# A change to a kernel

A Trainium2 kernel in raw Bass. Each change is traced through the code before it is run; then its result is given, and at the end why.

## The inputs

From the reference program:

~~~python
kernel_name = 'mk_decoder_preln_d1_seqx_r4_b2ba00'
~~~

The reference program's inputs, by name, type and shape:

~~~text
x: float32 [8, 256, 512]
ctx_2048: float32 [8, 256, 512]
mask_Bx1x2048_fk1: float32 [8, 1, 512]
L0_attn_Wq: float32 [2048, 512]
L0_attn_Wk: float32 [2048, 512]
L0_attn_Wv: float32 [2048, 512]
L0_attn_Wg: float32 [2048, 512]
L0_attn_Wo: float32 [512, 2048]
L0_attn_Ws1: float32 [16, 512]
L0_attn_Ws2: float32 [1024, 16]
L0_attn_bs2: float32 [1024]
L0_attn_g_norm_weight: float32 [128]
L0_xattn_Wq: float32 [256, 256]
L0_xattn_bq: float32 [256]
L0_xattn_Wk: float32 [256, 256]
L0_xattn_bk: float32 [256]
L0_xattn_Wv: float32 [256, 256]
L0_xattn_bv: float32 [256]
L0_ffn_weight1: bfloat16 [1408, 512]
L0_ffn_weight2: bfloat16 [1408, 512]
L0_ffn_weight3: bfloat16 [512, 1408]
~~~

## The kernel

This version passes the check below. Parts that the changes do not touch are left out, as marked.

~~~python
from contextlib import ExitStack
import numpy as np
import concourse.bass as bass
from concourse import mybir
F32 = mybir.dt.float32
F32R = mybir.dt.float32r
BF16 = mybir.dt.bfloat16
ALU = mybir.AluOpType
ACT = mybir.ActivationFunctionType
AX_X = mybir.AxisListType.X
B, T, D = 8, 256, 512
N_TOK = B * T
H, DK, M = 16, 128, 64
RANK = 16
P = 128
# ... lines 16 to 19 left out
UT = 512
UNITS = HT // UT
HTILES = HT // P
EPS = 1e-5
CLAMP = 32.0
# ... lines 25 to 39 left out
STRIPS = 96 + RANK + 1
PREPS = {0: 0, 1: 1, 16: 2, 17: 3}
ALL_GROUPS = HALVES * GROUPS
ALL_UNITS = UNITS * ALL_GROUPS
# ... lines 44 to 62 left out
def after(eng, sem, value):
    if not (isinstance(value, int) and value <= 0):
        eng.wait_ge(sem, value)
# ... lines 66 to 70 left out
    def sb(self, name, shape, dt=F32):
        return self.enter_context(self.nc.sbuf_tensor(f"{self.tag}_{name}", shape, dt))
# ... lines 73 to 88 left out
def fill_part(dma, tile, w, e, seg, halves, sem):
    z = slice(64 * e + 16 * seg, 64 * e + 16 * seg + 16)
# ... lines 91 to 122 left out
        return V.tensor_tensor(neg, neg, pos, ALU.add)
    return V.tensor_tensor(by_block(w), by_block(neg), of_part(deq), ALU.mult)
def self_attention(nc, signals, x_in, wqk, wvg, wo, gnorm, ws1, ws2, tables, masks, ident_in, x1_out,
                   nf4_in, scaler_dram, deq_dram, nf4_out,
                   big, xs, ctx_in, mask_in, wq, wk, bqk, rows_dram):
    with Scope(nc, "a") as s:
        sb, banks = s.sb, s.banks
        acc = sb("acc", [P, HTILES, D])
        xh, xl = (big[:, i * C * HT:(i + 1) * C * HT].rearrange("p (c t) -> p c t", c=C) for i in range(2))
        stats = sb("stats", [P, 2, 6])
        mv = sb("mv", [P, HTILES, 2])
        vare = sb("vare", [P, HTILES])
        rstd = sb("rstd", [P, HTILES])
        half_neg = sb("half_neg", [P, 8])
        qk_raw, vg_raw = sb("qk_raw", [P, C, 512]), sb("vg_raw", [P, C, 512])
        wo_raw = sb("wo_raw", [P, 2, D])
        wqk_h, wqk_l = sb("wqk_h", [P, C, 512], F32R), sb("wqk_l", [P, C, 512], F32R)
        wvg_h, wvg_l = sb("wvg_h", [P, C, 512], F32R), sb("wvg_l", [P, C, 512], F32R)
        wo_h, wo_l = sb("wo_h", [P, 2, D], F32R), sb("wo_l", [P, 2, D], F32R)
        gn = sb("gn", [P, 1])
        ws1r = sb("ws1r", [P, C, RANK])
        ws1_h, ws1_l = sb("ws1_h", [P, C, RANK], F32R), sb("ws1_l", [P, C, RANK], F32R)
        ws2x = sb("ws2x", [STRIPS, 2 * M])
        s1x = sb("s1x", [STRIPS, UNITS, P])
        rope = sb("rope", [P, 2, 256])
        mask = sb("mask", [P, 2, 384])
        tri = sb("tri", [P, 2, P])
        ident = sb("ident", [P, P])
        rm = sb("rm", [P, 2, 2, UT])
# ... lines 152 to 159 stand in the diff
        okmax, oksum, okeps = sb("okmax", [P, 8]), sb("oksum", [P, 8]), sb("okeps", [P, 8])
        qvT = sb("qvT", [P, UT])
        sq = sb("sq", [P, 8, P], BF16)
        okT = sb("okT", [P, UT])
        ms, mse, ors = sb("ms", [P, 8]), sb("mse", [P, 8]), sb("ors", [P, 8])
        ogf = sb("ogf", [P, 2, UT])
        ogh, ogl = sb("ogh", [P, 2, UT], F32R), sb("ogl", [P, 2, UT], F32R)
        wt = sb("wt", [P, UNITS, PART], BF16)
        neg, pos = sb("neg", [P, PART], BF16), sb("pos", [P, PART], BF16)
        lev = sb("lev", [P, 2, PART], BF16)
        inv, deq = sb("inv", [P, 3 * BPP]), sb("deq", [P, 3 * BPP], BF16)
        part_sum, mean = sb("part_sum", [P, 3]), sb("mean", [P, 3], BF16)
        qf, qi, smax = sb("qf", [SBP, 3, 2], BF16), sb("qi", [SBP, 3, 2]), sb("smax", [SBP, 3, 2])
        bqk_t = sb("bqk", [P, 4])
        xproj, xmask = qk_raw[:, 0:2, :].rearrange("p w (c n) -> p w c n", c=2), qk_raw[:, 2, :]
        xfull, xhi, xlo = vg_raw, wqk_h, wqk_l
# ... lines 176 to 182 stand in the diff
            cols = xs[0:SBP, tile // 2, 256 * (tile % 2):256 * (tile % 2) + (384 if dt == F32 else 192)]
            cols = cols if dt == F32 else cols.bitcast(BF16)
            return cols.rearrange("p (i a n) -> p i a n", i=3, a=2)
        listed, centred, coded, nearest, rebuilt = small(0, F32), small(2, BF16), small(3, BF16), small(4, F32), small(6, BF16)
        levels, edges = code_book()
        pj = banks("pj", 2)
        mid = banks("mid", 4)
        ps, paw, pok = mid[:, 0:1, :], mid[:, 1:3, :], mid[:, 3:4, :]
        po = banks("po", 2)
        (const_in, x_loaded, acc_in, ws2_in, qk_in, vg_in, wo_in, qk_split, vg_split, wo_split, qk_hi, vg_hi, wo_hi,
         stats_done, var_eps, rstd_done, xn_done, xn_trans, xh_done, xl_done,
         ws1_hi, ws1_done, s1_ready, s1_copied, filled,
# ... lines 195 to 201 stand in the diff
         x_first, ident_in_done, const_late, m_in, rows_a, rows_b, rows_out, cross_in, next_in, cross_w,
         cp_ready, cp_done, chi_done, clo_done, stack_0, wt_0, wt_1, nf4_step, nf4_stored) = signals.sems(
            "const_in x_loaded acc_in ws2_in qk_in vg_in wo_in qk_split vg_split wo_split qk_hi vg_hi wo_hi "
            "stats_done var_eps rstd_done xn_done xn_trans xh_done xl_done "
            "ws1_hi ws1_done s1_ready s1_copied filled "
# ... lines 207 to 213 stand in the diff
            "x_first ident_in_done const_late m_in rows_a rows_b rows_out cross_in next_in cross_w "
            "cp_ready cp_done chi_done clo_done stack_0 wt_0 wt_1 nf4_step nf4_stored")
        part_in = (wt_0, wt_1)
        raw_in = (raw_0, raw_1)
        SCALE_STEPS = 11
        LAST = ALL_UNITS - 1
        def began(n, k):
            return not isinstance(n, int) or n >= k
        def row_tiles(k):
            return min(4 * k, 18)
        def prepared(n):
            return isinstance(n, int) and n + 1 in PREPS
        def final(n):
            return isinstance(n, int) and n == LAST
        def last_group(g):
            return isinstance(g, int) and g == ALL_GROUPS - 1
        def scaled(n):
            return isinstance(n, int) and n in PREPS
        def units(fori, unit, core, between=lambda half: None):
            for half in range(HALVES):
                n, g = UNITS * GROUPS * half, GROUPS * half
                unit(n, g, 0, None)
                unit(n + 1, g, 1, None)
                unit(n + 2, g + 1, 0, None)
                between(half)
                with fori(g + 1, g + GROUPS - 1) as i:
                    unit(UNITS * i + 1, i, 1, 4 * half + 3)
                    unit(UNITS * i + 2, i + 1, 0, 4 * half + 3)
                unit(n + 15, g + 7, 1, None)
            core(LAST, 1)
        block = s.enter_context(nc.Block())
        @block.sync
        def _(sp):
# ... lines 247 to 261 left out
            def load_ws2(g, w):
                after(sp, s_ready, 4 * UNITS * g)
                for r in range(0, P, 32):
                    sp.dma_start(ws2x[r:r + RANK + 1, :], ws2[bass.ds(w, 1)].rearrange("g r n -> r (g n)")).then_inc(ws2_in, 16)
# ... lines 266 to 386 left out
        def _(act):
            def high_x(k):
                for tt in range(4):
                    t0 = UT * (k % 2) + P * tt
                    act.wait_ge(xn_trans, 4 * k + tt + 1)
                    nc.scalar.activation(xh[:, :, t0:t0 + P], pj[:, tt % 2, :].rearrange("p (c t) -> p c t", c=C),
                                         ACT.Copy).then_inc(xh_done, 1)
            def high_qk(g):
                act.wait_ge(qk_in, 16 * (g + 1))
                after(act, qk_ready, 4 * UNITS * g)
                nc.scalar.activation(wqk_h[:], qk_raw[:], ACT.Copy).then_inc(qk_hi, 1)
            def high_vg(g):
                act.wait_ge(vg_in, 16 * (g + 1))
                after(act, vg_ready, 4 * UNITS * g)
                nc.scalar.activation(wvg_h[:], vg_raw[:], ACT.Copy).then_inc(vg_hi, 1)
            def high_wo(g):
                if isinstance(g, int) and g == 0:
                    act.wait_ge(const_late, 48)
                act.wait_ge(wo_in, 16 * (g + 1))
                after(act, y_ready, 4 * UNITS * g)
                nc.scalar.activation(wo_h[:], wo_raw[:], ACT.Copy, scale=gn[:, 0:1]).then_inc(wo_hi, 1)
                act.wait_ge(wo_hi, 2 * g + 1)
                nc.scalar.activation(wo_raw[:], wo_raw[:], ACT.Copy, scale=gn[:, 0:1]).then_inc(wo_hi, 1)
            def cross_high(j):
                act.wait_ge(cp_done, j + 1)
                act.wait_ge(qk_ready, 4 * ALL_UNITS)
                nc.scalar.activation(xhi[:, j, :], xfull[:, j, :], ACT.Copy).then_inc(chi_done, 1)
            def gate(n, p, tt):
                if isinstance(n, int) and n == 0 and tt == 0:
                    act.wait_ge(rows_out, 16 * 11)
                act.wait_ge(vg_ready, 4 * n + tt + 1)
                if began(n, 2):
                    act.wait_ge(ogT_ready, 2 * n - 2)
                nc.scalar.activation(v[:, p, tt, :], pj[:, tt % 2, 0:256], ACT.Copy).then_inc(v_done, 1)
                nc.scalar.activation(gs[:, p, tt, :], pj[:, tt % 2, 256:512], ACT.Tanh, scale=0.5).then_inc(g_tanh, 1)
            def turned_ok(m):
                act.wait_ge(okT_ready, 8 * m + 8)
                after(act, ok_ready, m)
                nc.scalar.activation(okT[:], pok[:, 0, :], ACT.Copy).then_inc(okT_done, 1)
# ... lines 426 to 435 stand in the diff
            def squares(m):
                after(act, ms_eps, m)
                for b in range(2):
                    act.wait_ge(o_ready, 2 * m + b + 1)
                    for i in range(4):
                        nc.scalar.activation(sq[:, 4 * b + i, :], po[:, b, i * P:(i + 1) * P], ACT.Square,
                                             accum_out=ms[:, 4 * b + i:4 * b + i + 1]).then_inc(squared, 1)
            def high_out(l):
                for h in range(2):
                    act.wait_ge(ogT_ready, 2 * l + h + 1)
                    after(act, y_ready, 4 * l)
                    nc.scalar.activation(ogh[:, h, :], po[:, h, :], ACT.Copy).then_inc(ogh_done, 1)
                    after(act, ogl_done, 2 * l)
                    nc.scalar.activation(ogf[:, h, :], po[:, h, :], ACT.Copy).then_inc(ogf_done, 1)
            def unit(n, g, p, k0):
                m, l = n - 1, n - 2
                if began(n, 2):
                    high_out(l)
                if p == 0:
                    high_vg(g)
                act.wait_ge(clipped, n + 1)
                nc.scalar.activation(es[:, p], es[:, p], ACT.Exp).then_inc(es_done, 1)
# ... lines 458 to 464 stand in the diff
                gate(n, p, 0)
                if began(n, 1):
                    squares(m)
                if p == 1:
                    high_wo(g)
                gate(n, p, 1)
                gate(n, p, 2)
                gate(n, p, 3)
                if prepared(n):
                    high_x(PREPS[n + 1])
            def core(m, pm):
                high_out(m - 1)
                turned_ok(m)
                cross_high(0)
# ... lines 479 to 485 stand in the diff
                high_out(m)
            act.dma_start(m8, mask_in).then_inc(m_in, 16)
            act.dma_start(ident[:], ident_in).then_inc(ident_in_done, 16)
            act.dma_start(ws1r[:], ws1).then_inc(const_in, 16)
            act.dma_start(rope[:], tables).then_inc(const_in, 16)
            act.dma_start(tri[:], masks[:, 1, 0:256].rearrange("p (a b) -> p a b", a=2)).then_inc(const_late, 16)
            act.dma_start(mask[:], masks[:, 0:2, :]).then_inc(const_late, 16)
            act.dma_start(gn[:], gnorm).then_inc(const_late, 16)
            act.wait_ge(const_in, 32)
            nc.scalar.activation(ws1_h[:], ws1r[:], ACT.Copy).then_inc(ws1_hi, 1)
            high_x(0)
            high_qk(0)
            units(act.Fori, unit, core)
        @block.gpsimd
        def _(pool):
            def inverse_roots(k):
                for tt in range(4 if k < 4 else 2):
                    i = 4 * (k % 2) + tt
                    pool.wait_ge(var_eps, row_tiles(k) + tt + 1)
                    nc.gpsimd.tensor_tensor(rstd[:, i:i + 1], vare[:, i:i + 1], half_neg[:, 0:1], ALU.pow).then_inc(rstd_done, 1)
            def rope_add(n, j):
                dst = (qr, kr)[j]
                pool.wait_ge(roped_m, 4 * n + 2 * j + 2)
                after(pool, a_ready, 4 * n)
                nc.gpsimd.tensor_tensor(dst[:, 0, :], rm[:, 0, 0], rm[:, 1, 1], ALU.subtract).then_inc(roped, 1)
                nc.gpsimd.tensor_tensor(dst[:, 1, :], rm[:, 1, 0], rm[:, 0, 1], ALU.add).then_inc(roped, 1)
            def low_qk(g):
                pool.wait_ge(qk_hi, g + 1)
                nc.gpsimd.tensor_tensor(wqk_l[:], qk_raw[:], wqk_h[:].bitcast(F32), ALU.subtract).then_inc(qk_split, 1)
# ... lines 515 to 520 left out
            def below_max(m):
                if isinstance(m, int) and m == 0:
                    pool.wait_ge(rows_out, 16 * 11)
                pool.wait_ge(ok_max, m + 1)
                after(pool, prob_enz, m)
                after(pool, prob_sum, m)
                nc.gpsimd.tensor_tensor(prob[:].rearrange("p t h m -> p (t h) m"), okn[:].rearrange("p t h m -> p (t h) m"),
                                        okmax[:].rearrange("p (a o) -> p a o", o=1).to_broadcast([P, 8, M]),
                                        ALU.subtract).then_inc(ok_sub, 1)
            def scaled(m, pm):
                pool.wait_ge(prob_exp, m + 1)
                nc.gpsimd.tensor_tensor(okn[:].rearrange("p t h m -> p t (h m)"), prob[:].rearrange("p t h m -> p t (h m)"),
                                        enz[:, pm], ALU.mult).then_inc(prob_enz, 1)
# ... lines 534 to 540 left out
            def unit(n, g, p, k0):
                m = n - 1
                if began(n, 2):
# ... lines 544 to 546 left out
                if began(n, 1):
# ... lines 548 to 557 left out
                if began(n, 1):
# ... lines 559 to 576 left out
            nc.gpsimd.memset(s1x[:], 1.0).then_inc(filled, 1)
# ... lines 578 to 584 left out
        def _(dve):
# ... lines 586 to 608 left out
                    dve.wait_ge(next_in, 16)
                elif k:
                    dve.wait_ge(x_loaded, 16 * k + 16)
                for tt in range(4 if k < 4 else 2):
                    if k == 0 and tt in (0, 2):
                        dve.wait_ge((x_first, x_loaded)[tt // 2], 16)
                    i, seen = 4 * (k % 2) + tt, 2 * (row_tiles(k) + tt)
                    nc.vector.bn_stats(stats[:, tt % 2, :], xs[:, tt, :]).then_inc(stats_done, 1)
                    dve.wait_ge(stats_done, seen + 1)
                    nc.vector.bn_aggr(mv[:, i, :], stats[:, tt % 2, :]).then_inc(stats_done, 1)
                    dve.wait_ge(stats_done, seen + 2)
                    nc.vector.tensor_scalar(vare[:, i:i + 1], mv[:, i, 1:2], EPS, None, ALU.add).then_inc(var_eps, 1)
            def normalised(k):
                for tt in range(4 if k < 4 else 2):
                    i = 4 * (k % 2) + tt
                    dve.wait_ge(rstd_done, row_tiles(k) + tt + 1)
                    nc.vector.tensor_scalar(xs[:, tt, :], xs[:, tt, :], mv[:, i, 0:1], rstd[:, i:i + 1],
                                            ALU.subtract, ALU.mult).then_inc(xn_done, 1)
            def low_x(k):
                for tt in range(4):
                    t0 = UT * (k % 2) + P * tt
                    dve.wait_ge(xh_done, 4 * k + tt + 1)
                    nc.vector.tensor_tensor(xl[:, :, t0:t0 + P], pj[:, tt % 2, :].rearrange("p (c t) -> p c t", c=C),
                                            xh[:, :, t0:t0 + P].bitcast(F32), ALU.subtract).then_inc(xl_done, 1)
            def scores_in(k):
                p = k % 2
                dve.wait_ge(s1_ready, k + 1)
                dve.wait_ge(filled, 2)
                for tt in range(4):
                    nc.vector.tensor_copy(s1x[32 * tt:32 * tt + RANK, p, :], ps[0:RANK, 0, tt * P:(tt + 1) * P]).then_inc(s1_copied, 1)
# ... lines 639 to 646 stand in the diff
                if j == 0:
                    after(dve, roped, 4 * n)
                if j == 2:
                    dve.wait_ge(roped, 4 * n + 2)
                turned = rm[:, j % 2].rearrange("p s (b t) -> p s b t", b=2)
                pb = pj[:, j % 2, :].rearrange("p (s b t) -> p s b t", s=1, b=2).to_broadcast([P, 2, 2, 256])
                table = rope[:].rearrange("p s (b t) -> p s b t", b=1).to_broadcast([P, 2, 2, 256])
                nc.vector.tensor_tensor(turned, pb, table, ALU.mult).then_inc(roped_m, 1)
            def inverse_sums(n, p):
                dve.wait_ge(cum_ready, n + 1)
                if began(n, 2):
                    dve.wait_ge(prob_enz, n - 1)
                nc.vector.reciprocal(enz[:, p], ps[:, 0, :].rearrange("p (t m) -> p t m", t=4)).then_inc(enz_done, 1)
            def take_cross(j):
                if j == 0:
                    dve.wait_ge(cross_w, 64)
                    dve.wait_ge(vg_split, ALL_GROUPS)
                dve.wait_ge(cp_ready, j + 1)
                nc.vector.scalar_tensor_tensor(xfull[:, j, :], pj[:, j % 2, :], bqk_t[:, j:j + 1], xmask,
                                               ALU.add, ALU.mult).then_inc(cp_done, 1)
            def a_evac(n, i):
                if isinstance(n, int) and n == 0 and i == 0:
                    dve.wait_ge(rows_out, 16 * 11)
                dve.wait_ge(a_ready, 4 * n + i + 1)
                after(dve, o_ready, 2 * n)
                nc.vector.tensor_tensor(aw[:, i, :], paw[:, i % 2, 0:384], mask[:, 0, :], ALU.mult).then_inc(a_masked, 1)
            def ok_chain(m, pm):
                dve.wait_ge(ok_ready, m + 1)
                dve.wait_ge(enz_done, m + 1)
                after(dve, qvT_ready, m)
                nc.vector.tensor_tensor(okn[:].rearrange("p t h m -> p t (h m)"),
                                        pok[:, 0, :].rearrange("p (t m) -> p t m", t=4), enz[:, pm],
                                        ALU.mult).then_inc(ok_scaled, 1)
                dve.wait_ge(ok_scaled, m + 1)
                nc.vector.reduce_max(okmax[:], okn[:].rearrange("p t h m -> p (t h) m"), AX_X).then_inc(ok_max, 1)
            def ok_sum(m):
                dve.wait_ge(prob_exp, m + 1)
                nc.vector.reduce_sum(oksum[:], prob[:].rearrange("p t h m -> p (t h) m"), AX_X).then_inc(prob_sum, 1)
# ... lines 685 to 691 left out
            def w2_evac(m, i):
                dve.wait_ge(w2_ready, 4 * m + i + 1)
                nc.vector.tensor_tensor(aw[:, i, :], paw[:, i % 2, 0:384], mask[:, 1, :], ALU.mult).then_inc(w2_masked, 1)
# ... lines 695 to 761 left out
            def unit(n, g, p, k0):
                m, pm, l = n - 1, 1 - p, n - 2
                if isinstance(n, int) and n in (2, UNITS * GROUPS + 2):
# ... lines 765 to 770 left out
                if began(n, 2):
                    add_out(l, p, (0, 1))
                nf4(n, p, k0, 0)
                if began(n, 1):
                    ok_chain(m, pm)
                rotate(n, 1)
                if began(n, 1):
                    ok_sum(m)
                if began(n, 2):
                    add_out(l, p, (2, 3))
                if began(n, 1):
# ... lines 782 to 789 left out
                if isinstance(n, int) and n < 2:
                    scalers((3 * n, 3 * n + 1))
                rotate(n, 3)
                if isinstance(n, int) and n == 2:
                    rebuilt_scalers()
                if began(n, 1):
# ... lines 796 to 799 left out
                if began(n, 1):
                    w2_evac(m, 2)
                    w2_evac(m, 3)
                if isinstance(n, int) and n < 2:
                    scalers((3 * n + 2,))
                inverse_sums(n, p)
                if began(n, 1):
# ... lines 807 to 809 left out
                if began(n, 1):
# ... lines 811 to 819 left out
                if isinstance(n, int) and n == 1:
# ... lines 821 to 855 left out
        def _(pe):
            mm = nc.tensor.matmul
            def transposes_x(k, n, tiles):
                for tt in tiles:
                    pe.wait_ge(xn_done, 4 * k + tt + 1)
                    if tt < 2:
                        after(pe, gs_done, 4 * (n - 1) + 3 + tt)
                    else:
                        pe.wait_ge(xl_done, 4 * k + tt - 1)
                    for c in range(C):
                        last = nc.tensor.transpose(pj[:, tt % 2, c * P:(c + 1) * P], xs[:, tt, c * P:(c + 1) * P], ident[:])
                    last.then_inc(xn_trans, 1)
            def project_s1(k, n):
                pe.wait_ge(xl_done, 4 * k + 4)
                pe.wait_ge(ws1_done, 1)
                after(pe, enz_done, n)
                t0, i = UT * (k % 2), 0
                for wa, xa in ((ws1_h, xh), (ws1_l, xh), (ws1_h, xl)):
                    for c in range(C):
                        last = mm(ps[0:RANK, 0, :], wa[:, c, :], xa[:, c, t0:t0 + UT], start=i == 0, stop=i == 11)
                        i += 1
                last.then_inc(s1_ready, 1)
            def project_s(n, g, p):
                if isinstance(n, int) and n in PREPS:
                    pe.wait_ge(s1_copied, 4 * PREPS[n] + 4)
                pe.wait_ge(ws2_in, 64 * (g + 1))
                after(pe, enz_done, n)
                after(pe, a_masked, 4 * n)
                if began(n, 2):
# ... lines 885 to 901 stand in the diff
                    pe.wait_ge(qk_split, g + 1)
                if j < 2:
                    if isinstance(n, int) and n in PREPS:
                        pe.wait_ge(xl_done, 4 * PREPS[n] + 3 + j)
                    else:
                        pe.wait_ge(gs_done, 4 * (n - 1) + 3 + j)
                else:
                    pe.wait_ge(roped_m, 4 * n + j - 1)
                k = 0
                for wa, xa in ((wqk_h, xh), (wqk_l, xh), (wqk_h, xl)):
                    for c in range(C):
                        last = mm(pj[:, j % 2, :], wa[:, c, j * P:(j + 1) * P], xa[:, c, p * UT:(p + 1) * UT],
                                  start=k == 0, stop=k == 11)
                        k += 1
                last.then_inc(qk_ready, 1)
            def project_vg(n, g, p, tt):
                if tt == 0:
                    pe.wait_ge(vg_split, g + 1)
                if tt < 2:
                    pe.wait_ge(roped_m, 4 * n + 3 + tt)
                else:
                    pe.wait_ge(gs_done, 4 * n + tt - 1)
                t0 = p * UT + tt * P
                k = 0
                for xa, wa in ((xh, wvg_h), (xh, wvg_l), (xl, wvg_h)):
                    for c in range(C):
                        last = mm(pj[:, tt % 2, :], xa[:, c, t0:t0 + P], wa[:, c, :], start=k == 0, stop=k == 11)
                        k += 1
                last.then_inc(vg_ready, 1)
            def scores(n, b):
# ... lines 932 to 935 left out
                    pe.wait_ge(a_masked, 4 * n + 2)
                t0 = b * 256
                for col, k0, q0, width in ((0, t0, t0, 256), (256, t0 + P, t0 + P, P)):
                    for half in range(2):
                        for h in range(2):
                            z = slice(64 * h, 64 * h + 64)
                            last = mm(paw[:, h, col:col + width], kr[z, half, k0:k0 + P], qr[z, half, q0:q0 + width],
                                      start=half == 0, stop=half == 1)
                            if col and half:
                                last.then_inc(a_ready, 1)
            def causal(out, lhs, right, b):
                mm(out(0), lhs[:, 0:P], right(2 * b), start=True, stop=True)
                mm(out(1), lhs[:, P:2 * P], right(2 * b), start=True, stop=False)
                return mm(out(1), lhs[:, 2 * P:3 * P], right(2 * b + 1), start=False, stop=True)
            def ok(m, pm):
                after(pe, qvT_done, m)
                if not isinstance(m, int) or m < LAST:
                    pe.wait_ge(clipped, m + 2)
                for b in range(2):
                    for lhs, cols, out in ((2 * b, slice(0, 2 * P), 0), (2 * b + 1, slice(2 * P, 3 * P), P)):
                        for h in range(2):
                            i = 2 * b + h
                            pe.wait_ge(a_masked, 4 * m + i + 1)
                            width = cols.stop - cols.start
                            last = mm(pok[h * M:(h + 1) * M, 0, 2 * b * P + out:2 * b * P + out + width],
                                      es[:, pm, lhs, h * M:(h + 1) * M], aw[:, i, cols], start=out == 0, stop=out > 0)
                            last.then_inc(okT_ready, 1)
            def transposes_ok(m):
                pe.wait_ge(okT_done, m + 1)
# ... lines 965 to 996 stand in the diff
                pe.wait_ge(added, 4)
                mm(po[:, 0, 0:3], tri[:, 1, :], part_sum[:], start=True, stop=True).then_inc(summed, 1)
            def outputs(m, pm, b):
                if isinstance(m, int) and m == 1:
                    pe.wait_ge(scale_step, 1)
                after(pe, added, 4 * m)
                if b == 0:
                    pe.wait_ge(v_done, 4 * m + 4)
                for h in range(2):
                    i = 2 * b + h
                    pe.wait_ge(w2_masked, 4 * m + i + 1)
                    last = causal(lambda t: po[:, b, (2 * t + h) * P:(2 * t + h + 1) * P],
                                  aw[:, i, :], lambda t: v[:, pm, t, h * P:(h + 1) * P], b)
                last.then_inc(o_ready, 1)
            def out_transposes(m, pm):
                pe.wait_ge(og_done, 8 * m + 8)
                for h in range(2):
                    for tt in range(4):
                        last = nc.tensor.transpose(po[:, h, tt * P:(tt + 1) * P], gs[:, pm, tt, h * P:(h + 1) * P], ident[:])
                    last.then_inc(ogT_ready, 1)
            def project_out(l, g, tiles):
                pe.wait_ge(wo_split, g + 1)
                for tt in tiles:
                    if tt == 0:
                        pe.wait_ge(ogl_done, 2 * l + 2)
                    if tt >= 2:
                        pe.wait_ge(added, 4 * l + tt - 1)
                    k = 0
                    for h in range(2):
                        for oa, wa in ((ogh, wo_h), (ogh, wo_l), (ogl, wo_h)):
                            last = mm(po[:, tt % 2, :], oa[:, h, tt * P:(tt + 1) * P], wa[:, h, :], start=k == 0, stop=k == 5)
                            k += 1
                    last.then_inc(y_ready, 1)
            def unit(n, g, p, k0):
                m, pm, l = n - 1, 1 - p, n - 2
                if not scaled(n):
                    project_s(n, g, p)
                project_qk(n, g, p, 0)
                if scaled(n):
                    project_s(n, g, p)
                if began(n, 1):
                    ok(m, pm)
                if began(n, 2):
                    project_out(l, g - 1, (0, 1))
                if began(n, 1):
                    transposes_ok(m)
# ... lines 1043 to 1050 stand in the diff
                if isinstance(n, int) and n == 2:
# ... lines 1052 to 1063 stand in the diff
                    outputs(m, pm, 1)
                scores(n, 0)
                project_vg(n, g, p, 1)
                scores(n, 1)
                project_vg(n, g, p, 2)
                project_vg(n, g, p, 3)
                if prepared(n):
                    transposes_x(PREPS[n + 1], n + 1, (0, 1))
                if began(n, 1):
                    out_transposes(m, pm)
                if prepared(n):
                    transposes_x(PREPS[n + 1], n + 1, (2, 3))
                    project_s1(PREPS[n + 1], n + 1)
            def project_cross(j):
                if j == 0:
                    pe.wait_ge(cross_w, 64)
                    pe.wait_ge(xn_done, 18)
                if j < 2:
                    pe.wait_ge(gs_done, 4 * LAST + 3 + j)
                else:
                    pe.wait_ge(cp_done, j - 1)
                for c in range(2):
                    last = mm(pj[:, j % 2, :], xproj[:, j // 2, c, (j % 2) * P:(j % 2 + 1) * P], xs[:, 2 * (j // 2) + c, :],
                              start=c == 0, stop=c == 1)
                last.then_inc(cp_ready, 1)
            def core(m, pm):
                project_cross(0)
                project_cross(1)
                ok(m, pm)
                project_out(m - 1, ALL_GROUPS - 1, (0, 1))
                transposes_ok(m)
# ... lines 1095 to 1104 stand in the diff
                project_out(m, ALL_GROUPS - 1, range(4))
            pe.wait_ge(ident_in_done, 16)
            transposes_x(0, 0, range(4))
            project_s1(0, 0)
            units(pe.Fori, unit, core)
def cross_attention(nc, signals, spent, x1_in, ctx_in, mask_in, mask_cols, wq, wk, wv, bqk, bv, ident_in,
                    rows_dram, max_dram, x2_out, third, bv_t, w_raw, w_flat, big, xs):
    with Scope(nc, "x") as s:
        sb, banks = s.sb, s.banks
        Q0, K0 = stack_views(big)
        Q = [Q0, sb("Q1", [P, XH // 2, 512], F32R), third[0]]
        K = [K0, sb("K1", [P, XH // 2, 512], F32R), third[1]]
        xt = sb("xt", [P, 4, 2, 512])
        mb = sb("mb", [P, 4, 512])
        mc = sb("mc", [P, B, 4])
        xn, cx = xs[:, 0:2, :], xs[:, 2:4, :]
        stats, mv, carry = sb("stats", [P, 2, 6]), sb("mv", [P, 2, 2]), sb("carry", [P, 1])
        vare, rstd, half_neg = sb("vare", [P, 2]), sb("rstd", [P, 2]), sb("half_neg", [P, 2])
        wq_t, wk_t, wv_t = sb("wq", [P, 2, 256]), sb("wk", [P, 2, 256]), sb("wv", [P, 2, 256])
        bqk_t = sb("bqk", [P, 4])
        ident = sb("ident", [P, P])
        hi, lo = sb("hi", [P, 4, 512], F32R), sb("lo", [P, 4, 512], F32R)
        full = lo[:].bitcast(F32)
        vb = sb("vb", [P, 2, 256])
        vx = sb("vx", [P, 3, 4, XH, XD, 2])
        E = sb("E", [P, ESLOTS, 512])
        raw = sb("raw", [P, 2, 512])
        sums, att = sb("sums", [P, 2, 512]), sb("att", [P, 2, 512])
        mx = sb("mx", [P, 2, P])
        mT = sb("mT", [16, P], F32R)
        pd, pm, pa, pp = banks("pd", 3), banks("pm", 3), banks("pa"), banks("pp")
# ... lines 1136 to 1166 left out
        def _(sp):
# ... lines 1168 to 1188 left out
            def rows(u):
# ... lines 1190 to 1208 left out
            rows(0)
# ... lines 1210 to 1214 left out
            for t in range(QUADS):
                b = t // 4
                for q in range(4):
# ... lines 1218 to 1221 left out
                    if q == 1 and t + 1 < QUADS:
                        rows(t + 1)
# ... lines 1224 to 1243 left out
        def _(act):
            def high(b, j):
                act.wait_ge(pp_done, projected(b, j) + 1)
                nc.scalar.activation(hi[:, j, :], full[:, j, :], ACT.Copy).then_inc(hi_done, 1)
# ... lines 1248 to 1251 left out
            def take_weighted(u):
# ... lines 1253 to 1255 left out
                nc.scalar.activation(raw[:, u % 2, :], pa[:, 0, :], ACT.Copy).then_inc(raw_done, 1)
            for dst, src in ((ident, ident_in), (wq_t, wq), (wk_t, wk), (bqk_t, bqk)):
# ... lines 1258 to 1432 left out
        def _(pe):
            mm = nc.tensor.matmul
            def bank(b, j):
                return (pp, pa)[j % 2] if b < 2 else pp
            def project(b, j):
# ... lines 1438 to 1443 left out
                if j < 4:
                    w, src = ((wq_t, xn), (wk_t, cx))[j // 2]
                    for c in range(2):
                        last = mm(dst[:, 0, :], w[:, c, (j % 2) * P:(j % 2 + 1) * P], src[:, c, :], start=c == 0, stop=c == 1)
                else:
                    for k in range(2):
                        q = 2 * (j - 4) + k
                        for c in range(2):
                            last = mm(dst[:, 0, k * 256:(k + 1) * 256], cx[:, c, q * P:(q + 1) * P], wv_t[:, c, :],
                                      start=c == 0, stop=c == 1)
                last.then_inc(pp_ready, 1)
            def row_scores(u, q, i):
# ... lines 1456 to 1460 left out
                z = slice(64 * e, 64 * e + STACK_K - 1)
                mm(pm[:, k % 3, :], Q[b % 3][z, hp, q * P:(q + 1) * P], K[b % 3][z, hp, :], start=True, stop=True).then_inc(pm_ready, 1)
            def turn_max(u):
                k = turned_slot(u)
                pe.wait_ge(pm_done, max(k - 2, maxima_slot(u, 3, 3) + 1))
                nc.tensor.transpose(pm[:, k % 3, 0:P], mx[:, u % 2, :], ident[:]).then_inc(pm_ready, 1)
            def dot(t, q, i):
# ... lines 1468 to 1472 left out
                z = slice(64 * e, 64 * e + STACK_K)
                mm(pd[:, n % 3, :], K[b % 3][z, hp, q * P:(q + 1) * P], Q[b % 3][z, hp, :], start=True, stop=True).then_inc(dot_ready, 1)
            def weighted(t, q):
# ... lines 1476 to 1483 left out
                for i in range(4):
                    k = 16 * t + 4 * q + i
                    pe.wait_ge(exp_done, k + 1)
                    last = mm(pa[32 * i:32 * i + 32, 0, :], vx[:, b % 3, q, head(t, i)].rearrange("p d k -> p (d k)"),
# ... lines 1488 to 1522 left out
def feed_forward(nc, signals, spent, x2_in, raw, big, ident_in, identb_in, out):
    G = N_TOK // 512
    with Scope(nc, "f") as s:
        sb, banks = s.sb, s.banks
# ... lines 1527 to 1529 left out
        identb, ident = sb("identb", [P, P], BF16), sb("ident", [P, P])
# ... lines 1531 to 1598 left out
        def _(act):
            act.dma_start(ident[:], ident_in).then_inc(ident_done, 16)
            def take(i, r):
                act.wait_ge(w12_ready, 2 * r + i + 1)
                nc.scalar.activation((w1, w2)[i][:, :, r * P:(r + 1) * P], spread(turned(i, r)), ACT.Copy).then_inc(taken_act, 1)
            def take_w3(r):
                act.wait_ge(w3_ready, r + 1)
                nc.scalar.activation(w3[:, r, :].rearrange("p (d q) -> p q d", q=4), spread(po[:, r % 2, 0:256].bitcast(BF16)),
                                     ACT.Copy).then_inc(w3_taken, 1)
            def high(g, tt):
                act.wait_ge(t_ready, 4 * g + tt + 1)
                nc.scalar.activation(xh[:, :, tt * P:(tt + 1) * P], pt[:, tt % 2, :].rearrange("p (c t) -> p c t", c=C),
                                     ACT.Copy).then_inc(xh_done, 1)
            def step(g, more):
                for f in range(FT + 1):
# ... lines 1614 to 1621 left out
                    if f >= 1:
# ... lines 1623 to 1625 left out
                        nc.scalar.activation(hh[:, f - 1, :], hf[:, (f - 1) % 2, :], ACT.Copy).then_inc(hh_done, 1)
                        if isinstance(g, int) and g == 0:
# ... lines 1628 to 1643 left out
        def _(dve):
            V = nc.vector
            def norm_stats(g):
                first = isinstance(g, int) and g == 0
# ... lines 1648 to 1725 left out
        def _(pe):
            mm = nc.tensor.matmul
            pe.wait_ge(const_in, 16)
            def transpose_x(g, tt):
# ... lines 1730 to 1734 left out
                for c in range(C):
                    last = nc.tensor.transpose(pt[:, tt % 2, c * P:(c + 1) * P], xn[:, tt % 2, c * P:(c + 1) * P], ident[:])
# ... lines 1737 to 1762 left out
            def step(g, more):
                pe.wait_ge(xl_done, 4 * g + 4)
                for f in range(FT):
                    n = FT * g + f
                    for w, bank, ready, freed in ((w1, pa, a_ready, sil_done), (w2, pb, b_ready, hf_done)):
# ... lines 1768 to 1771 left out
                        for k, x in enumerate((xh, xl)):
                            for c in range(C):
                                last = mm(bank[:, f % 2, :], w[:, c, f * P:(f + 1) * P], x[:, c, :],
                                          start=k + c == 0, stop=k * C + c == 2 * C - 1)
                        last.then_inc(ready, 1)
                    if isinstance(g, int) and g == 0:
                        turn_w3(f)
                if isinstance(g, int) and g == 0:
# ... lines 1780 to 1783 left out
                for tt in range(4):
# ... lines 1785 to 1789 left out
                    for k, h in enumerate((hh, hl)):
                        for f in range(FT):
                            last = mm(po[:, tt % 2, :], h[:, f, tt * P:(tt + 1) * P], w3[:, f, :],
# ... lines 1793 to 1805 left out
def decoder(nc, a, out):
    x1 = nc.dram_tensor("x1_scratch", [B, 2, P, D], F32).ap()
    x2 = nc.dram_tensor("x2_scratch", [B, 2, P, D], F32).ap()
    rows = nc.dram_tensor("rows_scratch", [B, 11, 512], F32).ap()
# ... lines 1810 to 1813 left out
    with Scope(nc, "sx") as of_cross, Scope(nc, "sa") as of_self, Scope(nc, "q") as shared, Scope(nc, "w") as kept:
        big = shared.sb("big", [P, 2 * C * HT], F32R)
        xs = shared.sb("xs", [P, 4, D])
        self_attention(nc, of_self, a["x"], a["wqk"], a["wvg"], a["wo"], a["gnorm"], a["ws1"], a["ws2"],
                       a["tables"], a["masks"], a["ident"],
                       x1.rearrange("(h b) t p d -> h p (b t) d", h=HALVES), a["w"], scalers, rebuilt, weights,
                       big, xs, a["ctx"], a["mask"], a["wq"], a["wk"], a["bqk"], rows)
# ... lines 1821 to 1824 left out
        cross_attention(nc, of_cross, of_self.used, x1, a["ctx"], a["mask"], a["maskc"], a["wq"], a["wk"], a["wv"], a["bqk"], a["bv"],
                        a["ident"], rows, maxima, x2, third, bv_t, w_raw, weights, big, xs)
        of_self.close()
        of_ffn = kept.enter_context(Scope(nc, "sf"))
        feed_forward(nc, of_ffn, of_cross.used, x2.rearrange("(g b) t p d -> g (b t) p d", b=2), w_raw, big, a["ident"], a["identb"],
                     out.rearrange("(g b) (t p) d -> g (b t) p d", b=2, p=P))
def lay_out(i):
# ... lines 1832 to 1843 left out
    tri = np.triu(np.ones((P, P), np.float32))
    causal = np.concatenate([tri, np.ones((P, P), np.float32), tri], axis=1)
    return {
# ... lines 1847 to 1851 left out
        "ws1": c(i["L0_attn_Ws1"].reshape(RANK, C, P).transpose(2, 1, 0)),
        "ws2": c(np.concatenate([i["L0_attn_Ws2"].reshape(GROUPS, 2 * M, RANK).transpose(0, 2, 1),
# ... lines 1854 to 1867 left out
        "ident": np.eye(P, dtype=np.float32),
# ... lines 1869 to 1880 left out
~~~

## The check

Each version is built for the chip and then run in the instruction-level simulator with its race detector on. The run must end, and the outputs must be finite and agree with the reference within bounds. A version can fail by a data race, a semaphore race, a deadlock, NaN or inf, wrong values, a read of memory that it has not written, or a refusal by the build. The simulator fills memory that was never written with NaN and refuses most reads of bytes that still belong to an earlier tile. The race detector takes semaphore waits and drains, with what follows from them, as order. Queue order serves between TensorE's matmuls and transposes, except in the row-tile case below; on another engine it does not order a compute instruction's write after an earlier compute instruction's read, whatever the distance. It also counts as data races, when nothing orders them, two engines on one PSUM bank and 32-partition quadrant, reads included; two matmuls from different row tiles of one tiling mode into one bank and quadrant; and two Pool instructions in which different Q7 cores both read or both write the same 16 partitions, the cores being counted from each operand's start partition. A wait on an engine's compute instruction covers its earlier compute instructions. Most reads of SBUF or PSUM bytes last written under another tensor's name are refused, padding included.

## Change 1, to the kernel above

~~~diff
--- before.py
+++ after.py
@@ -152,8 +152,7 @@
         qr, kr = sb("qr", [P, 2, UT]), sb("kr", [P, 2, UT])
         v = sb("v", [P, 2, 4, 256])
         gs = sb("gs", [P, 2, 4, 256])
-        es, enz = sb("es", [P, 2, 4, P]), sb("enz", [P, 2, 4, P])
-        esT = sb("esT", [P, UT])
+        es, enz = sb("es", [P, 2, 4, 2 * P]), sb("enz", [P, 2, 4, P])
         aw = sb("aw", [P, 4, 384])
         okn = sb("okn", [P, 4, 2, M])
         prob = sb("prob", [P, 4, 2, M])
@@ -176,7 +175,7 @@
         Q0, K0 = stack_views(big)
         lines = [t[0:B].rearrange(how)[:, 512 * i:512 * i + 512]
                  for t, how, n in ((gs, "p a t n -> p (a t n)", 4), (v, "p a t n -> p (a t n)", 4), (aw, "p a n -> p (a n)", 3),
-                                   (prob, "p t h m -> p (t h m)", 1), (qvT, "p n -> p n", 1), (esT, "p n -> p n", 1)) for i in range(n)]
+                                   (prob, "p t h m -> p (t h m)", 1), (qvT, "p n -> p n", 1), (es, "p a t n -> p (a t n)", 1)) for i in range(n)]
         m8, ra, rb = lines[0:3]
         mq, mk = lines[3:8], lines[8:14]
         def small(tile, dt):
@@ -195,7 +194,7 @@
          s_ready, clipped, es_done, cum_ready, enz_done,
          qk_ready, roped_m, roped, vg_ready, v_done, g_tanh, gs_done,
          a_ready, a_masked, okT_ready, okT_done, ok_ready, ok_scaled, ok_max, ok_sub, prob_exp, prob_sum, eps_done,
-         prob_enz, qvT_ready, qvT_done, esT_ready, esT_done,
+         prob_enz, qvT_ready, qvT_done,
          w2_ready, w2_masked, o_ready, squared, ms_eps, ors_done, og_done,
          ogT_ready, ogf_done, ogh_done, ogl_done, y_ready, added, out_done,
          raw_0, raw_1, scaler_done, part_done, summed, inv_done, scale_step, flat_out, flat_in, deq_out, deq_loaded,
@@ -207,7 +206,7 @@
             "s_ready clipped es_done cum_ready enz_done "
             "qk_ready roped_m roped vg_ready v_done g_tanh gs_done "
             "a_ready a_masked okT_ready okT_done ok_ready ok_scaled ok_max ok_sub prob_exp prob_sum eps_done "
-            "prob_enz qvT_ready qvT_done esT_ready esT_done "
+            "prob_enz qvT_ready qvT_done "
             "w2_ready w2_masked o_ready squared ms_eps ors_done og_done "
             "ogT_ready ogf_done ogh_done ogl_done y_ready added out_done "
             "raw_0 raw_1 scaler_done part_done summed inv_done scale_step flat_out flat_in deq_out deq_loaded "
@@ -426,10 +425,6 @@
             def exponent(m):
                 act.wait_ge(ok_sub, m + 1)
                 nc.scalar.activation(prob[:], prob[:], ACT.Exp).then_inc(prob_exp, 1)
-            def turned_es(m):
-                act.wait_ge(esT_ready, m + 1)
-                after(act, w2_ready, 4 * m)
-                nc.scalar.activation(esT[:], ps[:, 0, :], ACT.Copy).then_inc(esT_done, 1)
             def turned_qv(m):
                 act.wait_ge(qvT_ready, m + 1)
                 nc.scalar.activation(qvT[:], pok[:, 0, :], ACT.Copy).then_inc(qvT_done, 1)
@@ -458,7 +453,6 @@
                 if began(n, 1):
                     turned_ok(m)
                     exponent(m)
-                    turned_es(m)
                     turned_qv(m)
                 if p == 1 and not last_group(g):
                     high_qk(g + 1)
@@ -479,7 +473,6 @@
                 cross_high(1)
                 exponent(m)
                 cross_high(2)
-                turned_es(m)
                 cross_high(3)
                 turned_qv(m)
                 squares(m)
@@ -639,8 +632,8 @@
             def clip(n, p):
                 dve.wait_ge(s_ready, 4 * n + 4)
                 if began(n, 2):
-                    dve.wait_ge(esT_ready, n - 1)
-                nc.vector.tensor_scalar(es[:, p], mid[:, :, 0:P], CLAMP, -CLAMP,
+                    dve.wait_ge(w2_ready, 4 * (n - 1))
+                nc.vector.tensor_scalar(es[:, p], mid[:, :, 0:2 * P], CLAMP, -CLAMP,
                                         ALU.min, ALU.max).then_inc(clipped, 1)
             def rotate(n, j):
                 dve.wait_ge(qk_ready, 4 * n + j + 1)
@@ -885,17 +878,19 @@
                     pe.wait_ge(qvT_done, n - 1)
                 for tt in range(4):
                     rows = slice(32 * tt, 32 * tt + RANK + 1)
-                    mm(mid[:, tt, 0:P], s1x[rows, p, :], ws2x[rows, :], start=True, stop=True).then_inc(s_ready, 1)
+                    mm(mid[:, tt, 0:P], s1x[rows, p, :], ws2x[rows, :], start=True, stop=True)
+                for tt in range(4):
+                    rows = slice(32 * tt, 32 * tt + RANK + 1)
+                    mm(mid[:, tt, P:2 * P], ws2x[rows, :], s1x[rows, p, :], start=True, stop=True).then_inc(s_ready, 1)
             def cumsum(n, p):
                 if isinstance(n, int) and n == 0:
                     pe.wait_ge(const_late, 48)
                 pe.wait_ge(es_done, n + 1)
-                after(pe, esT_done, n)
                 for b in range(2):
                     c0, c1 = 2 * b * P, (2 * b + 1) * P
-                    mm(ps[:, 0, c0:c0 + P], tri[:, 0, :], es[:, p, 2 * b, :], start=True, stop=True)
-                    mm(ps[:, 0, c1:c1 + P], tri[:, 1, :], es[:, p, 2 * b, :], start=True, stop=False)
-                    last = mm(ps[:, 0, c1:c1 + P], tri[:, 0, :], es[:, p, 2 * b + 1, :], start=False, stop=True)
+                    mm(ps[:, 0, c0:c0 + P], tri[:, 0, :], es[:, p, 2 * b, 0:P], start=True, stop=True)
+                    mm(ps[:, 0, c1:c1 + P], tri[:, 1, :], es[:, p, 2 * b, 0:P], start=True, stop=False)
+                    last = mm(ps[:, 0, c1:c1 + P], tri[:, 0, :], es[:, p, 2 * b + 1, 0:P], start=False, stop=True)
                 last.then_inc(cum_ready, 1)
             def project_qk(n, g, p, j):
                 if j == 0:
@@ -965,32 +960,23 @@
                 for tt in range(4):
                     last = nc.tensor.transpose(pok[:, 0, tt * P:(tt + 1) * P], okT[:, tt * P:(tt + 1) * P], ident[:])
                 last.then_inc(ok_ready, 1)
-            def transposes_es(m, pm):
-                if isinstance(m, int) and m == LAST:
-                    pe.wait_ge(enz_done, m + 1)
-                else:
-                    pe.wait_ge(clipped, m + 2)
-                for tt in range(4):
-                    last = nc.tensor.transpose(ps[:, 0, tt * P:(tt + 1) * P], es[:, pm, tt, :], ident[:])
-                last.then_inc(esT_ready, 1)
             def transposes_qv(m):
                 pe.wait_ge(prob_enz, m + 1)
                 for tt in range(4):
                     last = nc.tensor.transpose(pok[:, 0, tt * P:(tt + 1) * P],
                                                okn[:, tt].rearrange("p h m -> p (h m)"), ident[:])
                 last.then_inc(qvT_ready, 1)
-            def weights2(m, i):
+            def weights2(m, pm, i):
                 b, h = i // 2, i % 2
                 if i == 0:
-                    pe.wait_ge(esT_done, m + 1)
                     pe.wait_ge(qvT_done, m + 1)
                 if i < 2:
                     pe.wait_ge(a_masked, 4 * m + 3 + i)
                 else:
                     pe.wait_ge(w2_masked, 4 * m + i - 1)
                 t0, r = b * 256, slice(h * M, (h + 1) * M)
-                mm(paw[:, i % 2, 0:256], esT[r, t0:t0 + P], qvT[r, t0:t0 + 256], start=True, stop=True)
-                mm(paw[:, i % 2, 256:384], esT[r, t0 + P:t0 + 256], qvT[r, t0 + P:t0 + 256],
+                mm(paw[:, i % 2, 0:256], es[r, pm, 2 * b, P:2 * P], qvT[r, t0:t0 + 256], start=True, stop=True)
+                mm(paw[:, i % 2, 256:384], es[r, pm, 2 * b + 1, P:2 * P], qvT[r, t0 + P:t0 + 256],
                    start=True, stop=True).then_inc(w2_ready, 1)
             def sum_scalers():
                 pe.wait_ge(part_done, 1)
@@ -1043,8 +1029,6 @@
                 project_qk(n, g, p, 1)
                 if began(n, 2):
                     project_out(l, g - 1, (2, 3))
-                if began(n, 1):
-                    transposes_es(m, pm)
                 project_qk(n, g, p, 2)
                 if began(n, 1):
                     transposes_qv(m)
@@ -1052,12 +1036,12 @@
                     sum_scalers()
                 project_qk(n, g, p, 3)
                 if began(n, 1):
-                    weights2(m, 0)
-                    weights2(m, 1)
+                    weights2(m, pm, 0)
+                    weights2(m, pm, 1)
                 project_vg(n, g, p, 0)
                 if began(n, 1):
-                    weights2(m, 2)
-                    weights2(m, 3)
+                    weights2(m, pm, 2)
+                    weights2(m, pm, 3)
                 cumsum(n, p)
                 if began(n, 1):
                     outputs(m, pm, 0)
@@ -1095,10 +1079,9 @@
                 project_cross(2)
                 project_out(m - 1, ALL_GROUPS - 1, (2, 3))
                 project_cross(3)
-                transposes_es(m, pm)
                 transposes_qv(m)
                 for i in range(4):
-                    weights2(m, i)
+                    weights2(m, pm, i)
                 outputs(m, pm, 0)
                 outputs(m, pm, 1)
                 out_transposes(m, pm)
~~~

### Trace

Step 1. The hunks, in order.
- Allocation: `es` goes from [P,2,4,P] to [P,2,4,2P] and `esT` goes. Per partition, 4096 + 2048 B become 8192 B, a growth of 2 KiB.
- `lines`: the fourteenth staging line moves from `esT` to the first 512 elements of `es[0:B]`.
- Semaphore tuple and name string: `esT_ready` and `esT_done` leave both.
- ACT: `turned_es` and its two calls go.
- DVE `clip`: the guard becomes `w2_ready >= 4*(n-1)`; it reads 256 columns of each of four `mid` banks.
- PE `project_s`: a second set of four matmuls writes `mid[:, tt, P:2P]`; `s_ready` moves to that set.
- `cumsum`: the `esT_done` wait goes; operands are sliced 0:P.
- `transposes_es` goes; `weights2` takes `pm` and reads `es[r, pm, .., P:2P]`.
- `unit` and `core`: call sites follow.

Step 2. Do the new matmuls give the old transpose? `mm(mid[:, tt, P:2 * P], ws2x[rows, :], s1x[rows, p, :])` has a stationary of 17 x 128 and a moving operand of 17 x 128, so the output is (head, m) by token. That equals the transpose of `mid[:, tt, 0:P]`. Clamp and Exp are elementwise, so `es[.., P:2P]` holds what `esT` held for that tile. With b=1, `esT[r, 256:384]` becomes tile 2b=2 and `esT[r, 384:512]` tile 3; these match. `qvT[r]` and `es[r]` both start at partition 0 or 64. Operands are legal: SBUF in, PSUM out, 256 fp32 columns used in one bank.

Step 3. Bank and row tiles in `project_s`: tile tt sits at rows 32*tt and writes bank tt in both loops. Bank 2, for example, is written only by row tile 64 here. Different row tiles never share a bank within the set. The second `start=True` clears the written-bits of the bank but not the data, and nothing accumulates there, so columns 0:P survive.

Step 4. Does `s_ready` still mean everything is done? It rises four per unit, on the last four matmuls. At n=0 `clip` waits for 4, at n=5 for 24. PE matmuls complete in program order per the Trainium skill's TensorE page, so the first loop is covered as well. `load_ws2` waits `4*UNITS*g`, an unchanged count.

Step 5. Are the wider columns of `mid` free? Bank 0 was last read by `inverse_sums(n-1)`, covered by `after(pe, enz_done, n)`. Banks 1 and 2 were last read by `a_evac(n-1)`, covered by `a_masked 4n`. Bank 3 was last read by `turned_qv(n-2)`, covered by `qvT_done n-1`. `cumsum(n)` overwrites bank 0 after `es_done n+1`, which ACT raises only after `clipped n+1`; with no transposes in that bank, the removed `esT_done` wait has nothing left to protect.

Step 6. Can `clip(n)` overwrite `es[:, p]` while unit n-2 is still in use? Its readers on PE are `cumsum(n-2)`, `ok(n-2)` and `weights2(n-2)`, the last raising `w2_ready` to 4*(n-1). For n=2 the wait is 4, exactly unit 0's four. The wait covers earlier PE instructions. No cycle: `weights2(n-2)` is issued in PE unit n-1, before `scores(n-1)`, and its evacuation belongs to DVE unit n-1.

Step 7. Is `weights2(m)` ordered after the Exp that made its stationary? `cumsum(m)` on the same PE waited `es_done m+1` one unit earlier. In `core`, `cumsum(LAST)` ran in the last unit. Ordered.

Step 8. The staging line. The list has 4 + 4 + 3 + 1 + 1 + 1 = 14 lines; `mq` is 3:8 and `mk` is 8:14, eleven together, which agrees with the eleven rows behind `rows_out, 16 * 11`. So the last `mk` line is now `es[0:8, 0, 0:2, :]`: parity 0, tiles 0 and 1, partitions 0 to 7. Who first overwrites each staging tensor, and is that after `rows_out`?
- `gs`, `v`: ACT `gate(0, p, 0)` waits `rows_out`.
- `aw`: DVE `a_evac(0, 0)` waits `rows_out`.
- `prob`: Pool `below_max(0)` waits `rows_out`.
- `qvT`: ACT `turned_qv(0)` in unit 1 follows `gate(0, ..)` on that queue.
- Old `esT`: ACT `turned_es(0)` in unit 1 likewise followed that gate.
- New `es`: DVE `clip(0, 0)` writes `es[:, 0]` in unit 0. Its only waits are `dve.wait_ge(s_ready, 4 * n + 4)`, as `began(0, 2)` is false.

Step 9. Could one of the existing `rows_out` waits precede `clip(0, 0)` all the same? ACT's gate stands after `act.wait_ge(clipped, n + 1)` and the Exp in `unit`, so it comes after the clip. DVE's `a_evac(0, 0)` waits `a_ready`, which comes from `scores(0, 0)`, issued after `cumsum(0)`, which waits `es_done 1`, hence after the clip. Pool's wait is in unit 1's work. All three printed guards therefore lie downstream of the clip. The chain ahead of it, `s_ready` from `project_s(0)`, rests on `ws2_in` and `s1_copied`; neither depends on the printed row output. ACT's Exp also writes `es[:, 0]` before the gate.

Step 10. Consequence: `clip(0, 0)` and the Exp write `es[0:8, 0, 0:2, :]` while the row's producer may still be filling that line and the outgoing DMA to `rows_dram` may still be reading it. The outgoing DMA's read against this DVE write needs a semaphore wait that covers it; the DMA page of the Trainium skill says the full increment is what shows the transfer over. The lines that fill and send the rows, and the DVE preamble, are left out; the printed guards stand only at later first writers.

Step 11. Remaining places. The tuple and name string drop the same two names at the same position. Other `es` users slice 0:P or `h*M:(h+1)*M`, inside the first half. The SBUF total cannot be formed; growth is small.

Step 12. Weighing: the arithmetic, PSUM reuse and steady-state `es` reuse hold. The aliasing of the last mask row onto `es` moves its first overwrite from unit 1, behind the gate, to unit 0, ahead of every printed `rows_out` wait. The forecast is a data race between `clip(0, 0)` and the row staging or its DMA. Wrong mask rows would be the value-level effect.

Verdict before the run: it fails with a data race (chance of passing: 6 in 100).

### Result

The version failed with a data race.

~~~text
RaceCondition: Single-core race (core 0)
WRITE(a_es) without proper synchronization with prior op READ(a_es) that updates sa_rows_out to 176, but this WRITE only waited on sa_rows_out >= 0. The prior op is SDMA packets on HWDGE queue of SP (qSPDynamicHW) engines 0,1,2,3,4,5,6,7 (#20 on engine 0).
Prior Instruction I-73 :  SP DMACopy out=[dt.float32@rows_scratch_set+5120:[[5632, 8], [1, 512]]] in=[dt.float32@a_es_set:[[2048, 8], [1, 512]]] queue=qSPDynamicHW mode=Copy oob_is_err=True cce_op=AluOpType.bypass single_packet=False ant_dge_precooked=True  update:S[sa_rows_out]+=16
Current Instruction I-2450 : DVE TensorScalarPtr wait:S[sa_s_ready]>=4 out=[dt.float32@a_es_set:[[2048, 128], [1, 1024]]] in=[dt.float32@a_mid_set:[[2048, 128], [512, 4], [1, 256]], 32, -32] op0=AluOpType.min reverse0=False op1=AluOpType.max reverse1=False apply_transpose=False is_tensor_scalar_addr=False is_scalar_tensor_tensor=False is_tensor_tensor_scan=False negate_second_output=False  update:S[sa_clipped]++1
  F
~~~

## Trying a fix

Steps 8 to 10 found this fault: I-73 is the DMA of row 10 (5120 / 512) out of the last `mk` line, I-2450 is `clip(0, 0)`, and 176 is 16 * 11. That line needs a tensor first overwritten behind `rows_out`; `okn` supplies it.

~~~diff
--- before.py
+++ after.py
@@ -176,5 +176,5 @@
         lines = [t[0:B].rearrange(how)[:, 512 * i:512 * i + 512]
                  for t, how, n in ((gs, "p a t n -> p (a t n)", 4), (v, "p a t n -> p (a t n)", 4), (aw, "p a n -> p (a n)", 3),
-                                   (prob, "p t h m -> p (t h m)", 1), (qvT, "p n -> p n", 1), (es, "p a t n -> p (a t n)", 1)) for i in range(n)]
+                                   (prob, "p t h m -> p (t h m)", 1), (qvT, "p n -> p n", 1), (okn, "p t h m -> p (t h m)", 1)) for i in range(n)]
         m8, ra, rb = lines[0:3]
         mq, mk = lines[3:8], lines[8:14]
~~~

`okn` holds 4 * 2 * 64 = 512 floats, exactly one line, and costs no new space. Its first printed writer, `ok_chain(0)`, needs `ok_ready`, which follows `a_masked` and so `a_evac(0, 0)` with its wait for 176. No wait is added, so no new cycle arises. An earlier use of `okn` in left-out lines is unlikely; a fault of the transposed scores hidden behind this race remains the main risk. Chance of passing: 88 in 100.

The patched version passed the check.

The run confirms the cure: the row's staging line is now first overwritten behind the existing wait, with the row's contents and the transposed scores kept. The printed lines show no second place to mend. That no left-out line writes `okn` earlier was a guess in the forecast; the check raised nothing against it. The patched version was not run on a chip.

## Why change 1 failed

The race detector's rule, given under the check, decides it: a compute instruction's write must be ordered, by a semaphore wait or a drain or what follows from them, after the earlier DMA read. Before the change, `turned_es(0)` in unit 1, behind `gate(0, ..)` on ACT, gave `esT` that order. The DMA page of the Trainium skill says only the full increment shows a transfer finished, so a chip could send clipped scores as a mask row. Whether its timing would do so is not run.

The trace in hindsight. The forecast of the trace was right; steps 8 and 9 decided it and hold. Two sentences of step 5 are not true for every unit. Ahead of units 0, 1, 16 and 17, `project_s1` refills bank 0 and `scores_in`, not `inverse_sums(n-1)`, reads it last. The `s1_copied` wait in `project_s` covers that read. Ahead of unit 1, bank 3 was last read by `clip(0, 0)`, not by a `turned_qv`; the wait for `a_masked` 4 covers that read, because `a_evac(0, ..)` comes after the clip by the chain in step 9. So the step's conclusion stands, and the patched version passed with it. Step 10 left open whether the row's producer or the outgoing DMA collides; the message names the DMA's read. Step 9 could speak only of the printed waits ahead of the clip; "only waited on sa_rows_out >= 0" settles that no order from a left-out line reached it.

To carry over. When a change moves a staging alias to another buffer, find that buffer's first later writer and check that it runs after the wait for the staging DMA's full count; a guard that stood ahead of the old buffer's first writer may come too late for the new one.
